# Half-precision, tile-relative one-hot construction for the edge aggregation, with a new one-hot layout and smaller edge index storage

A Trainium2 kernel in raw Bass, reviewed for correctness before it was run.

## The reference

~~~python
import numpy as np
import jax
import jax.numpy as jnp
def _softmax(x, axis=-1):
    return jax.nn.softmax(x, axis=axis)
def _gelu(x):
    return jax.nn.gelu(x, approximate=True)
def _silu(x):
    return jax.nn.silu(x)
def _sigmoid(x):
    return jax.nn.sigmoid(x)
def _layernorm(x, axis=-1, eps=1e-05):
    m = jnp.mean(x, axis=axis, keepdims=True)
    v = jnp.var(x, axis=axis, keepdims=True)
    return (x - m) / jnp.sqrt(v + eps)
def _scatter_add(tgt, idx, src, axis=0):
    return tgt.at[idx].add(src)
def _segment_sum(src, seg, n):
    return jax.ops.segment_sum(src, seg, n)
kernel_name = 'mk_gps_d1_gnn_r8_dc9ed9'
def setup_inputs(seed: int=0):
    np.random.seed(seed)
    _w = jnp.asarray
    def _rec_inputs():
        import jax
        import jax.numpy as jnp
        _gk = jax.random.key(seed)
        x = -0.0003713 + 1 * jax.random.normal(jax.random.fold_in(_gk, 1), (6250, 256), jnp.float32)
        src = jax.random.randint(jax.random.fold_in(_gk, 2), (100000,), 0, 6250, jnp.int32)
        dst = jnp.minimum((6250 * jax.random.uniform(jax.random.fold_in(_gk, 3), (100000,)) ** 2.0).astype(jnp.int32), 49999)
        _o = jnp.argsort(dst, stable=True)
        src = src[_o]
        dst = dst[_o]
        return (x, src, dst)
    x, src, dst = _rec_inputs()
    def _L0_gnn_setup():
        import jax, jax.numpy as jnp
        import numpy as np
        N_NODES = 6250
        N_EDGES = 100000
        IN_SIZE = 256
        OUT_SIZE = 256
        key = jax.random.key(seed)
        k1, k2, k3, k4, k5 = jax.random.split(key, 5)
        x = jax.random.normal(k1, (N_NODES, IN_SIZE), dtype=jnp.float32)
        bound = 1.0 / np.sqrt(IN_SIZE)
        W = jax.random.uniform(k2, (IN_SIZE, OUT_SIZE), minval=-bound, maxval=bound, dtype=jnp.float32)
        b = jax.random.uniform(k3, (OUT_SIZE,), minval=-bound, maxval=bound, dtype=jnp.float32)
        edge_src = jax.random.randint(k4, (N_EDGES,), 0, N_NODES, dtype=jnp.int32)
        edge_dst = jax.random.randint(k5, (N_EDGES,), 0, N_NODES, dtype=jnp.int32)
        return {'x': x, 'W': W, 'b': b, 'edge_src': edge_src, 'edge_dst': edge_dst}
    _L0_gnn_all = _L0_gnn_setup()
    _L0_gnn_in = {k: v for k, v in _L0_gnn_all.items() if k in ('W', 'b')}
    del _L0_gnn_all
    def _L0_mix_setup():
        import jax, jax.numpy as jnp
        import numpy as np
        D_MODEL = 256
        NUM_HEADS = 8
        DEPTH = D_MODEL // NUM_HEADS
        B, L = (32, 512)
        def _feature_map(x):
            return jax.nn.elu(x) + 1.0
        key = jax.random.key(seed)
        ks = jax.random.split(key, 9)
        sc = 1.0 / np.sqrt(D_MODEL)
        return {'x': jax.random.normal(ks[0], (B, L, D_MODEL), dtype=jnp.float32), 'wq': jax.random.normal(ks[1], (D_MODEL, D_MODEL), dtype=jnp.float32) * sc, 'bq': jnp.zeros((D_MODEL,), dtype=jnp.float32), 'wk': jax.random.normal(ks[2], (D_MODEL, D_MODEL), dtype=jnp.float32) * sc, 'bk': jnp.zeros((D_MODEL,), dtype=jnp.float32), 'wv': jax.random.normal(ks[3], (D_MODEL, D_MODEL), dtype=jnp.float32) * sc, 'bv': jnp.zeros((D_MODEL,), dtype=jnp.float32), 'wo': jax.random.normal(ks[4], (D_MODEL, D_MODEL), dtype=jnp.float32) * sc, 'bo': jnp.zeros((D_MODEL,), dtype=jnp.float32)}
    _L0_mix_all = _L0_mix_setup()
    _L0_mix_in = {k: v for k, v in _L0_mix_all.items() if k in ('wq', 'bq', 'wk', 'bk', 'wv', 'bv', 'wo', 'bo')}
    del _L0_mix_all
    def _L0_ffn_setup():
        import math
        import jax, jax.numpy as jnp
        import numpy as np
        CAPACITY_FACTOR = 1.25
        key = jax.random.key(seed)
        ks = jax.random.split(key, 5)
        B, L, D, F, E = (8, 1024, 256, 1024, 8)
        h = jax.random.normal(ks[0], (B, L, D), dtype=jnp.float32)
        gate_w = jax.random.normal(ks[1], (D, E), dtype=jnp.float32) * 0.02
        gate_b = jnp.zeros((E,), dtype=jnp.float32)
        w1 = jax.random.normal(ks[2], (E, D, F), dtype=jnp.float32) * (1.0 / math.sqrt(D))
        b1 = jnp.zeros((E, F), dtype=jnp.float32)
        w2 = jax.random.normal(ks[3], (E, F, D), dtype=jnp.float32) * (1.0 / math.sqrt(F))
        b2 = jnp.zeros((E, D), dtype=jnp.float32)
        return {'h': h, 'gate_w': gate_w, 'gate_b': gate_b, 'w1': w1, 'b1': b1, 'w2': w2, 'b2': b2}
    _L0_ffn_all = _L0_ffn_setup()
    _L0_ffn_in = {k: v for k, v in _L0_ffn_all.items() if k in ('gate_w', 'gate_b', 'w1', 'b1', 'w2', 'b2')}
    del _L0_ffn_all
    return {'x': x, 'src': src, 'dst': dst, 'L0_gnn_W': _L0_gnn_in['W'], 'L0_gnn_b': _L0_gnn_in['b'], 'L0_mix_wq': _L0_mix_in['wq'], 'L0_mix_bq': _L0_mix_in['bq'], 'L0_mix_wk': _L0_mix_in['wk'], 'L0_mix_bk': _L0_mix_in['bk'], 'L0_mix_wv': _L0_mix_in['wv'], 'L0_mix_bv': _L0_mix_in['bv'], 'L0_mix_wo': _L0_mix_in['wo'], 'L0_mix_bo': _L0_mix_in['bo'], 'L0_ffn_gate_w': _L0_ffn_in['gate_w'], 'L0_ffn_gate_b': _L0_ffn_in['gate_b'], 'L0_ffn_w1': _L0_ffn_in['w1'], 'L0_ffn_b1': _L0_ffn_in['b1'], 'L0_ffn_w2': _L0_ffn_in['w2'], 'L0_ffn_b2': _L0_ffn_in['b2']}
def reference(x, src, dst, L0_gnn_W, L0_gnn_b, L0_mix_wq, L0_mix_bq, L0_mix_wk, L0_mix_bk, L0_mix_wv, L0_mix_bv, L0_mix_wo, L0_mix_bo, L0_ffn_gate_w, L0_ffn_gate_b, L0_ffn_w1, L0_ffn_b1, L0_ffn_w2, L0_ffn_b2):
    import jax
    import jax.numpy as jnp
    def _L0_gnn_ref(x, W, b, edge_src, edge_dst):
        import jax, jax.numpy as jnp
        import numpy as np
        N_NODES = 6250
        N_EDGES = 100000
        IN_SIZE = 256
        OUT_SIZE = 256
        Wh = x @ W + b
        m = Wh[edge_src]
        summed = jax.ops.segment_sum(m, edge_dst, num_segments=N_NODES)
        deg = jax.ops.segment_sum(jnp.ones((edge_dst.shape[0],), dtype=x.dtype), edge_dst, num_segments=N_NODES)
        h = summed / jnp.maximum(deg, 1.0)[:, None]
        return h
    def _L0_mix_ref(x, wq, bq, wk, bk, wv, bv, wo, bo):
        import jax, jax.numpy as jnp
        import numpy as np
        D_MODEL = 256
        NUM_HEADS = 8
        DEPTH = D_MODEL // NUM_HEADS
        B, L = (32, 512)
        def _feature_map(x):
            return jax.nn.elu(x) + 1.0
        b, l, _ = x.shape
        q = (x @ wq + bq).reshape(b, l, NUM_HEADS, DEPTH)
        k = (x @ wk + bk).reshape(b, l, NUM_HEADS, DEPTH)
        v = (x @ wv + bv).reshape(b, l, NUM_HEADS, DEPTH)
        q = _feature_map(q)
        k = _feature_map(k)
        kv = jnp.einsum('blhd,blhe->bhde', k, v)
        k_sum = jnp.sum(k, axis=1)
        qkv = jnp.einsum('blhd,bhde->blhe', q, kv)
        normalizer = jnp.einsum('blhd,bhd->blh', q, k_sum) + 1e-06
        out = qkv / normalizer[..., None]
        out = out.reshape(b, l, D_MODEL)
        return out @ wo + bo
    def _L0_ffn_ref(h, gate_w, gate_b, w1, b1, w2, b2):
        import math
        import jax, jax.numpy as jnp
        import numpy as np
        CAPACITY_FACTOR = 1.25
        B, L, D = h.shape
        E = gate_w.shape[1]
        T = B * L
        C = max(1, math.ceil(CAPACITY_FACTOR * T / E))
        x = h.reshape(T, D)
        logits = x @ gate_w + gate_b
        probs = jax.nn.softmax(logits, axis=-1)
        idx = jnp.argmax(probs, axis=-1)
        prb = jnp.take_along_axis(probs, idx[:, None], axis=1)[:, 0]
        one_hot = jax.nn.one_hot(idx, E, dtype=jnp.float32)
        pos = (jnp.cumsum(one_hot, axis=0) * one_hot).sum(-1).astype(jnp.int32) - 1
        kept = pos < C
        pos_safe = jnp.where(kept, pos, C)
        buf = jnp.zeros((E, C, D), dtype=h.dtype).at[idx, pos_safe].set(x, mode='drop')
        hmid = jax.nn.relu(jnp.einsum('ecd,edf->ecf', buf, w1) + b1[:, None, :])
        ybuf = jnp.einsum('ecf,efd->ecd', hmid, w2) + b2[:, None, :]
        pos_g = jnp.minimum(pos, C - 1)
        y_tok = ybuf[idx, pos_g] * (prb * kept)[:, None]
        y = y_tok.reshape(B, L, D)
        y = jnp.nan_to_num(y, nan=0.0, posinf=10000.0, neginf=-10000.0)
        return y
    xn = _layernorm(x, axis=-1)
    x = x + _L0_gnn_ref(xn, L0_gnn_W, L0_gnn_b, src, dst) + _L0_mix_ref(xn[None], L0_mix_wq, L0_mix_bq, L0_mix_wk, L0_mix_bk, L0_mix_wv, L0_mix_bv, L0_mix_wo, L0_mix_bo)[0]
    x = x + _L0_ffn_ref(_layernorm(x, axis=-1)[None], L0_ffn_gate_w, L0_ffn_gate_b, L0_ffn_w1, L0_ffn_b1, L0_ffn_w2, L0_ffn_b2)[0]
    return x
_drawn_inputs = setup_inputs
def setup_inputs(seed=0):
    import zlib
    import numpy as np
    out = dict(_drawn_inputs(seed))
    spreads = {'L0_mix_bq': (0.0, 0.8),
     'L0_mix_bk': (0.0, 0.8),
     'L0_mix_bv': (0.0, 0.1),
     'L0_mix_bo': (0.0, 0.1),
     'L0_ffn_gate_b': (0.0, 0.1),
     'L0_ffn_b1': (0.0, 0.617),
     'L0_ffn_b2': (0.0, 0.438)}
    factors = {'L0_mix_wq': 5.956, 'L0_mix_wk': 3.626, 'L0_mix_wv': 2.972}
    for name, (base, spread) in spreads.items():
        noise = np.random.default_rng([zlib.crc32(name.encode()), seed]).standard_normal(out[name].shape)
        drawn = base * np.exp(spread * noise) if base else spread * noise
        out[name] = jnp.asarray(drawn.astype(out[name].dtype))
    for name, factor in factors.items():
        out[name] = (out[name] * factor).astype(out[name].dtype)
    return out
~~~

## The kernel before

This version passed the check below.

Parts that the change does not touch are left out, as marked.

~~~python
from contextlib import ExitStack
import concourse.bass as bass
from concourse import mybir
F32 = mybir.dt.float32
F16 = mybir.dt.float16
I32 = mybir.dt.int32
ALU = mybir.AluOpType
ACT = mybir.ActivationFunctionType
AX = mybir.AxisListType.X
P = 128
D = 256
DK = D // P
DX = D + 1
DC = D - 1
HEADS = 8
HD = D // HEADS
HB = P // HD
N = 6250
NT = -(-N // P)
LAST = N - (NT - 1) * P
E = 100000
EC = -(-E // P)
G = 4
RQ = 7
FIRST = 4
RING = RQ * G
TRIPS = 2
BODY = TRIPS * RQ
IDX = BODY * G
HALF = IDX // 2
EQ = -(-EC // (G * BODY)) * BODY
TURNS = EQ // BODY
ECP = EQ * G
PACK = 256
EBLK = -(-ECP // P)
OQ = 4
EARLY = 4
NB = 4
BATCHES = -(-NT // NB)
ESTG = 1024
NX = 8
F = 1024
FC = F // P
CAP = 977
SLOTS = 1024
JOBS = SLOTS // P
LO = 2048.0
ROW = D + 4
C_RSTD, C_NMR, C_PRB, C_TOK = D, D + 1, D + 2, D + 3
RB = 6
RING_X = -(-(RQ - FIRST) * G * D // DX) - 1
LAG = RQ - 2
KB = 4
HALF_B = NB // 2
TICKS = [t for t in range(RING_X, NT) if t % 3]
BEHIND = 2
T0 = 8
LEAD = 3
END = NT + BEHIND
J0 = END - T0
PLANNED = J0 + LEAD
JB = 4
FB = 4
PB = 8
GW = D + NX
BIG = 1.0e6
EPS = 1e-5
PAD_DST = 100000.0
MAGIC = 1.5 * 2.0 ** 23
def gps_block(nc, x, src, dst, gnn_w, gnn_b, wq, bq, wk, bk, wv, bv, wo, bo,
              gate_w, gate_b, w1, b1, w2, b2, out):
    table = nc.dram_tensor("table", [NT * P, 2 * D], F16).ap()
    rows = nc.dram_tensor("rows", [NX * SLOTS + P, ROW], F32).ap()
    rows_t = rows.rearrange("(s p) d -> s p d", p=P)
    x_t = x[0:(NT - 1) * P, :].rearrange("(t p) d -> t p d", p=P)
    out_t = out[0:(NT - 1) * P, :].rearrange("(t p) d -> t p d", p=P)
    w1_v = w1.rearrange("e (k p) f -> (e k) p f", p=P)
    with ExitStack() as ctx:
        def sb(name, shape, dt=F32):
            return ctx.enter_context(nc.sbuf_tensor(name, shape, dt))
        def bank(name):
            return ctx.enter_context(nc.psum_tensor(name, [P, 512], F32))
        def sem(name):
            return ctx.enter_context(nc.semaphore(name))
        w2s = sb("w2s", [P, NX * FC * D])
        tall = w2s[:, 0:NT * D].bitcast(F16).rearrange("p (t d) -> p t d", d=2 * D)
        up = NT * D
        upper = [up + 2 * ESTG]
        def upper_of(n):
            upper[0] += n
            assert upper[0] <= NX * FC * D
            return w2s[:, upper[0] - n:upper[0]]
        edges = w2s[:, up:up + 2 * ESTG]
        wks = w2s[:, up:up + DK * GW].rearrange("p (k n) -> p k n", k=DK)
        wvs = w2s[:, up + 528:up + 1040].rearrange("p (k n) -> p k n", k=DK)
        kb = w2s[:, 0:KB * D].rearrange("p (b n) -> p b n", b=KB)
        kr = w2s[:, KB * D:2 * KB * D].rearrange("p (b n) -> p b n", b=KB)
        wos = upper_of(DK * GW).rearrange("p (k n) -> p k n", k=DK)
        bks = w2s[:, up + 1040:up + 1296]
        iota_row = upper_of(P)
        bounds = upper_of(2 * NT).rearrange("p (a t) -> p a t", a=2)
        lh_row = upper_of(2 * 64)[0:1, :].rearrange("p (a t) -> p a t", a=2)
# ... lines 103 to 108 left out
        x0 = FIRST * G * D
        gathered = shared[:, 0:RING * D].bitcast(F16).rearrange("p (s d) -> p s d", d=2 * D)
        dif = shared[:, 0:NB * D].rearrange("p (b d) -> p b d", d=D)
        xall = shared[:, x0:x0 + NT * DX].rearrange("p (t d) -> p t d", d=DX)
# ... lines 113 to 129 left out
        ss = part_of(D)
        tb = part_of(D)
        xres = part_of(D)
        set0 = RING * D + DK * GW + D
        gs = shared[:, set0:set0 + DK * DX].rearrange("p (k n) -> p k n", k=DK)
        gt = shared[:, set0 + 600:set0 + 600 + DK * D].rearrange("p (k n) -> p k n", k=DK)
        ksr = shared[:, set0 + 1200:set0 + 1200 + D]
        kvt = shared[:, set0 + 1500:set0 + 1500 + DK * P].rearrange("p (k n) -> p k n", k=DK)
        early0 = NB * D
        turned_w = shared[:, early0:early0 + 2 * DK * D].rearrange("p (w k n) -> p w k n", w=2, k=DK)
        wide_b = shared[:, early0 + 2 * DK * D:early0 + 2 * DK * D + 2 * DK * P].rearrange("p (w k n) -> p w k n", w=2, k=DK)
        w_last = shared[:, early0 + 1800:early0 + 1800 + D]
        b1s = sb("b1s", [P, NX * FC])
        wqs = sb("wqs", [P, DK, D])
        wgs = sb("wgs", [P, DK, GW])
        ks = sb("ks", [P, DK, P])
        gws = sb("gws", [P, DK, NX])
        gbias = sb("gbias", [P, DK])
        gcon = sb("gcon", [P, 2, NX])
        xgs = sb("xgs", [P, NT, NX])
        std = sb("std", [P, NT])
        bqs = sb("bqs", [P, DK])
        gbs = sb("gbs", [P, NX])
        ident = sb("ident", [P, P])
        tri = sb("tri", [P, P])
        c16 = sb("c16", [P, 4, P], F16)
        zero16, ones16, tri16 = c16[:, 0, :], c16[:, 1, :], c16[:, 2, :]
        any16 = c16[:, :, :].rearrange("p a b -> p (a b)")
        expert_m8 = sb("expert_m8", [P, NX])
        eps = sb("eps", [P, 2])
        src_t = sb("src_t", [P, ECP], I32)
        dst_t = sb("dst_t", [P, ECP])
        cmin = sb("cmin", [P, EBLK])
        cmax = sb("cmax", [P, EBLK])
        chunk_id = sb("chunk_id", [P, EBLK])
        chunk_i = sb("chunk_i", [P, EBLK], I32)
        lohi = sb("lohi", [NT, 2])
        new_col = sb("new_col", [NT, 1])
        spans = sb("spans", [1, 2, 64], I32)
        words = spans[0:1, 0, :]
        rounds = spans[0:1, 1, 0:1]
        last_job = spans[0:1, 1, 1:2]
        tail_n = spans[0:1, 1, 2:3]
        planw = sb("planw", [1, PB * 2], I32)
        ends = sb("ends", [1, 3, NT], I32)
        idx = sb("idx", [P, IDX], I32)
        onehot = sb("onehot", [P, OQ, G, P], F16)
        sel_f = onehot[:, :, :, :].rearrange("p a b c -> p (a b c)").bitcast(F32)
        tile_iota = sb("tile_iota", [P, P])
        mv = sel_f[:, 0:2 * NT].rearrange("p (t a) -> p t a", a=2)
        rstd = sel_f[:, 2 * NT:3 * NT]
        iota_i = tile_iota[:, :].bitcast(I32)
        stats = sb("stats", [P, 2, NB, 6])
        deg = sb("deg", [P, 2])
        rdeg = sb("rdeg", [P, 2])
        rows_sb = sb("rows_sb", [P, RB, ROW])
        empty = rows_sb[:, 0, :]
        row_at = sb("row_at", [P, RB], I32)
        jtok = sb("jtok", [P, FB], I32)
        lg = sb("lg", [P, 5, NX])
        sc = sb("sc", [P, 12])
        oh16 = sb("oh16", [P, NX], F16)
        cnt16 = sb("cnt16", [P, NX], F16)
        rn = sb("rn", [P, 2])
        sd = sb("sd", [P, 1])
        tok = sb("tok", [P, 1])
        wts = sb("wts", [1, NX + 1])
        pend = sb("pend", [1, NX + 1])
        psel = sb("psel", [1, NX + 1])
        pst = sb("pst", [1, 3, NX + 1])
        ptmp = sb("ptmp", [1, 2, NX + 1])
        pout = sb("pout", [1, 4])
        pA = bank("pA")
        pD = bank("pD")
        pT = bank("pT")
        pQ = bank("pQ")
        pH0 = bank("pH0")
        pH1 = bank("pH1")
        pY = bank("pY")
        pX = bank("pX")
        names = """w_in wg_ok w_late w_more w_big consts iota_ok ident_ok e_src e_dst e_padded e_f32 e_ps e_copied e_bound e_bt e_lohi
          e_rowps e_row e_newps e_new e_baseps spans_ok idx_ok x_pad zeroed tab_st rows_z ln_stats ln_std ln_rs ln_xn ln_xv
# ... lines 212 to 217 left out
        S = {n: sem(n) for n in names}
        landed = [sem(f"landed{j}") for j in range(RQ)]
        x_in = [sem(f"x_in{i}") for i in range(BATCHES)]
        block = ctx.enter_context(nc.Block())
# ... lines 222 to 239 left out
        def turned(t):
            return (pD, pA)[t % 2][:, 0:D]
        def keys_ps(t):
            return (pT, pQ, pX, pY)[t % KB][:, 0:GW]
# ... lines 244 to 249 left out
        def load_plan(eng, j, k):
            top = NX * SLOTS // P if k == 0 else NX - 1
            return eng.value_load(planw[0:1, bass.ds(j % PB * 2 + k, 1)], min_val=0, max_val=top)
        @block.sync
        def _(sp):
# ... lines 255 to 264 left out
            for a, name in ((0, "e_dst"), (1, "e_src")):
                v = dst if a == 0 else src
                t = edge_f(a).bitcast(I32)
                sp.dma_start(t[:, 0:full // P // P, :], v[0:full].rearrange("(b r e) -> r b e", r=P, e=P)).then_inc(S[name], 16)
                sp.dma_start(t[0:(mid - full) // P, EBLK - 1, :], v[full:mid].rearrange("(r e) -> r e", e=P)).then_inc(S[name], 16)
# ... lines 270 to 291 left out
            for i in range(1, NX):
                sp.dma_start(rows_t[i * JOBS:(i + 1) * JOBS, :, :].rearrange("s p d -> p s d"),
                             empty.rearrange("p (a d) -> p a d", a=1).broadcast_to([P, JOBS, ROW])).then_inc(S["zeroed"], 16)
            sp.wait_ge(S["ms_ok"], 2)
            sp.dma_start(bob, bo.partition_broadcast(P)).then_inc(S["bo_in"], 16)
            sp.dma_start(xres, x_t[0, :, :]).then_inc(S["xr_in"], 16)
            def load_res(t, last=False):
# ... lines 299 to 302 left out
                else:
                    sp.dma_start(xres, x_t[bass.ds(t, 1), :, :].rearrange("t p d -> p (t d)")).then_inc(S["xr_in"], 16)
            def store_x1(t, last=False):
                sp.wait_ge(S["x1_ok"], t + 1)
# ... lines 307 to 309 left out
                else:
                    sp.dma_start(out_t[bass.ds(t, 1), :, :].rearrange("t p d -> p (t d)"),
                                 rows_sb[:, bass.ds(t % RB, 1), 0:D].rearrange("p a d -> p (a d)")).then_inc(S["row_st"], 16)
            def stored(t):
                sp.wait_ge(S["row_st"], t * 16 + 16)
                sp.sem_inc(S["row_stored"], 1)
            def load_rows(j, scattered, first=False):
# ... lines 317 to 326 left out
                sp.dma_start(jrow[:, bass.ds(j % JB, 1), :].rearrange("p a d -> p (a d)"),
                             rows_t[bass.ds(tile, 1), :, :].rearrange("t p d -> p (t d)")).then_inc(S["j_in"], 16)
            def load_weights(j, first=False):
                e = load_plan(sp, j, 1)
                for h, (used, name) in enumerate((("h0_ps", "w1a_in"), ("h1_ps", "w1b_in"))):
                    if not first:
                        sp.wait_ge(S[used], j)
                        hold(sp, "sp_hold")
                    sp.dma_start(w1b[:, h, :, :], w1_v[bass.ds(e * DK, DK), :, h * 512:h * 512 + 512].rearrange("k p f -> p k f")).then_inc(S[name], 16)
            def load_bias(j, first=False):
                e = load_plan(sp, j, 1)
                if not first:
                    sp.wait_ge(S["y_sb"], j)
                    hold(sp, "sp_hold")
                sp.dma_start(b2r, b2[bass.ds(e, 1), :].broadcast_to([P, D])).then_inc(S["b2_in"], 16)
            def load_out(e):
                sp.dma_start(w2s[:, bass.ds(e * FC * D, FC * D)].rearrange("p (c d) -> p c d", c=FC),
                             w2[bass.ds(e, 1), :, :].rearrange("e (c p) d -> p (e c) d", p=P)).then_inc(S["w_big"], 16)
            def step(t, rows=True, weights=True, bias=True, big=False):
                if not isinstance(t, int) or 1 <= t <= NT:
# ... lines 347 to 383 left out
        def _(g):
            g.memset(edges[:, 0:ESTG].bitcast(I32), int(PAD_DST)).then_inc(S["e_padded"], 1)
            g.memset(edges[:, ESTG:2 * ESTG].bitcast(I32), 0).then_inc(S["e_padded"], 1)
            g.memset(xall[:, NT - 1, 0:D], 0.0).then_inc(S["x_pad"], 1)
            g.iota(iota_i, [[1, P]], base=0, channel_multiplier=0).then_inc(S["iota_ok"], 1)
            g.iota(chunk_i[:, :], [[P, EBLK]], base=0, channel_multiplier=1).then_inc(S["iota_ok"], 1)
            g.memset(ident[:, :], 0.0).then_inc(S["consts"], 1)
# ... lines 391 to 398 left out
            g.memset(empty[:, 0:C_TOK], 0.0).then_inc(S["rows_z"], 1)
            g.memset(empty[:, C_TOK:ROW].bitcast(I32), N).then_inc(S["rows_z"], 1)
            g.wait_ge(S["consts"], 9)
            g.affine_select(out=ident[:, :], in_=ident[:, :], compare_op=ALU.not_equal, fill=1.0, base=0,
# ... lines 403 to 406 left out
            g.dma_start(rows_t[0:JOBS, :, :].rearrange("s p d -> p s d"),
                        empty.rearrange("p (a d) -> p a d", a=1).broadcast_to([P, JOBS, ROW])).then_inc(S["scat_done"], 16)
            g.dma_start(rows_t[NX * JOBS, :, :], empty).then_inc(S["fin_sc"], 16)
            for i in range(BATCHES):
                g.wait_ge(S["ln_rs"], i + 1)
                for t in batch_tiles(i)[0:HALF_B]:
                    g.tensor_scalar(xall[:, t, 0:D], xall[:, t, 0:D], mv[:, t, 0:1], rstd[:, t:t + 1],
                                    ALU.subtract, ALU.mult).then_inc(S["ln_xn"], 1)
            def pick(t, n, f):
                if n == 1:
# ... lines 417 to 460 left out
            def copy_idx(i, half):
                o = half * HALF
                g.tensor_copy(idx[:, o:o + HALF], src_t[:, bass.ds((i % TURNS) * IDX + o, HALF)]).then_inc(S["idx_ok"], 1)
            def gather(i, q, tile=None, tend=None, done_r=None):
                s = q % RQ
                first = isinstance(i, int) and i == 0
# ... lines 467 to 469 left out
                if q % RQ == 0:
                    g.wait_ge(S["idx_ok"], i * 2 + q // RQ + 1)
                    hold(g, "pool_hold")
                g.wait_ge(S["slots"], f + 1)
                hold(g, "pool_hold")
                for j in range(G):
                    g.indirect_dma_start(gathered[:, s * G + j, :], None, table[:, :],
                                         bass.IndirectOffsetOnAxis(ap=idx[:, q * G + j:q * G + j + 1], axis=0)).then_inc(landed[s], 16)
                if not (first and q == 0):
                    report((s - 1) % RQ, (i * TRIPS + (q - 1) // RQ + 1) * 16 * G)
# ... lines 480 to 506 left out
        def _(a):
            a.dma_start(wgs[:, 0, 0:D], gnn_w[0:P, :]).then_inc(S["w_in"], 16)
            a.dma_start(wgs[0:P - 1, 1, 0:D], gnn_w[P:DC, :]).then_inc(S["w_in"], 16)
            a.dma_start(wgs[P - 1:P, 1, 0:D], gnn_b.rearrange("(a n) -> a n", a=1)).then_inc(S["w_in"], 16)
            a.dma_start(w_last, gnn_w[DC:D, :].broadcast_to([P, D])).then_inc(S["w_in"], 16)
            a.dma_start(wos[:, :, 0:D], wo.rearrange("(k p) n -> p k n", p=P)).then_inc(S["w_in"], 16)
            a.dma_start(gws[:, :, :], gate_w.rearrange("(k p) n -> p k n", p=P)).then_inc(S["w_in"], 16)
# ... lines 514 to 563 left out
            def ready(t):
                a.wait_ge(S["rdeg_ok"], t + 1)
                a.sem_inc(S["act_hold"], 1)
                a.activation(ss, pA[:, 0:D], ACT.Copy, scale=rdeg[:, 0:1]).then_inc(S["ah_ok"], 1)
            def query(t, den=True):
                if isinstance(t, int) and t == 0:
# ... lines 570 to 640 left out
        def _(pe):
# ... lines 642 to 695 left out
            pe.wait_ge(S["gc_ok"], 1)
            for k in range(DK):
                pe.matmul(gp[k][:, 0:DX], zero16, any16[:, 0:DX], start=True, stop=False)
            pe.wait_ge(S["w_late"], 16 * 4)
            pe.wait_ge(S["spans_ok"], 1)
            def project(t):
                if t >= KB:
                    pe.wait_ge(S["kb_ok"], t - KB + 1)
                for k in range(DK):
                    ins = pe.matmul(keys_ps(t), xts[:, t, k, :], wks[:, k, :], start=(k == 0), stop=(k == DK - 1))
                ins.then_inc(S["k_ps"], 1)
            def sum_keys(t, b, rows_n=P, last=False):
                pe.wait_ge(S["kk_ok"], t + 1)
                for k in range(DK):
                    ins = pe.matmul(gp[k][:, 0:DX], kr[0:rows_n, b, k * P:(k + 1) * P], xall[0:rows_n, t, :], start=False, stop=last)
                ins.then_inc(S["kv_used"], 1)
            pe.sem_inc(S["kv_used"], KB)
            pe.sem_inc(S["slots"], FIRST)
            pe.sem_inc(S["oh_slots"], OQ - 1)
            with pe.register("held") as at_r, pe.register("pair") as pair_r, pe.register("now") as now_r, pe.register("last") as last_r:
                pe.reg_mov(at_r, 0)
                pe.reg_mov(pair_r, 1)
                def load_span(t):
                    return pe.value_load(words[0:1, bass.ds(t, 1)], min_val=1, max_val=EQ * NT * PACK)
                def add(f, final):
                    n = pe.snap(pair_r)
                    pe.wait_ge(S["relayed"], f + 1)
                    pe.sem_inc(S["pe_hold"], 1)
                    pe.wait_ge(S["oh_ready"], n + 1)
                    for j in range(G):
                        m = pe.matmul(pA[:, :], onehot[:, n % OQ, j, :], gathered[:, (f % RQ) * G + j, :], start=False,
                                      stop=final and j == G - 1)
                        if j == 0:
                            m.then_inc(S["oh_slots"], 1)
                        if j == G - 1:
                            m.then_inc(S["agg_done" if final else "slots"], 1)
                    pe.reg_add(pair_r, pair_r, 1)
                def sum_start(w):
                    lo = pe.snap(w // PACK)
                    pe.reg_mov(now_r, lo)
                    pe.reg_mov(last_r, lo + w % PACK - 1)
                    at_ = pe.snap(at_r)
                    with pe.If(at_ < lo):
                        with pe.Fori(at_, lo) as f:
                            pe.wait_ge(S["relayed"], f + 1)
                            pe.sem_inc(S["slots"], 1)
                        pe.sem_inc(S["pe_hold"], 1)
                    pe.matmul(pA[:, :], zero16, any16, start=True, stop=False)
                def sum_some():
                    now, last = pe.snap(now_r), pe.snap(last_r)
                    with pe.If(now < last):
                        add(now, False)
                        pe.reg_add(now_r, now_r, 1)
                        pe.sem_inc(S["pe_hold"], 1)
                def sum_rest():
                    now, last = pe.snap(now_r), pe.snap(last_r)
                    with pe.If(now < last):
                        with pe.Fori(now, last) as f:
                            add(f, False)
                        pe.sem_inc(S["pe_hold"], 1)
                    add(last, True)
                    pe.reg_mov(at_r, last)
                def query(t):
                    for m in range(DK):
                        for k in range(DK):
                            ins = pe.matmul(pQ[:, m * P:(m + 1) * P], wqs[:, k, m * P:(m + 1) * P],
                                            xts[:, bass.ds(t, 1), k, :].rearrange("p t n -> p (t n)"),
                                            start=(k == 0), stop=(k == DK - 1))
                    return ins
# ... lines 765 to 788 left out
                def expert(j):
# ... lines 790 to 793 left out
                    for c in range(FC):
                        if c % (FC // 2) == 0:
                            pe.wait_ge(S["h_sb"], j * 2 + (1 if c == 0 else 2))
                            pe.sem_inc(S["pe_hold"], 1)
                        ins = pe.matmul(pY[:, 0:D], hs[:, c, :], w2s[:, bass.ds(e * FC * D + c * D, D)], start=(c == 0), stop=(c == FC - 1))
                    ins.then_inc(S["y_ps"], 1)
                def hidden(j):
# ... lines 801 to 915 left out
        def _(v):
# ... lines 917 to 929 left out
            def edge_values(a):
                v.wait_ge(S[("e_dst", "e_src")[a]], 48)
                v.tensor_copy(edge_f(a).rearrange("p b e -> p (b e)"), edge_f(a).bitcast(I32).rearrange("p b e -> p (b e)")).then_inc(S["e_f32"], 1)
            def edge_limits():
                v.wait_ge(S["e_f32"], 2)
# ... lines 935 to 939 left out
            def edge_columns(a):
# ... lines 941 to 943 left out
                v.tensor_copy(t[:, 0:512], b0[:, :])
                v.tensor_copy(t[:, 512:ECP], b1_[:, 0:ECP - 512]).then_inc(S["e_copied"], 1)
            def moments(i):
                for j, t in enumerate(batch_tiles(i)):
                    ins = v.bn_aggr(mv[:, t, :], stats[:, i % 2, j, :])
                ins.then_inc(S["ln_stats"], 1)
            def rest(t):
                if t >= NB:
                    v.wait_ge(S["ln_lo"], t - NB + 1)
                v.wait_ge(S["ln_hi"], t + 1)
                v.tensor_tensor(dif[:, t % NB, 0:DC], xall[:, t, 0:DC], tall[:, t, 0:DC], ALU.subtract).then_inc(S["ln_dif"], 1)
            def gate_columns():
                c.mark(v.memset(new_row[:, :], 0.0))
# ... lines 957 to 979 left out
            for i in range(BATCHES):
# ... lines 981 to 984 left out
                for t in batch_tiles(i)[HALF_B:]:
                    v.tensor_scalar(xall[:, t, 0:D], xall[:, t, 0:D], mv[:, t, 0:1], rstd[:, t:t + 1],
                                    ALU.subtract, ALU.mult).then_inc(S["ln_xv"], 1)
                if i + 2 < BATCHES:
                    v.wait_ge(x_in[i + 2], 16)
# ... lines 990 to 1012 left out
            c.wait()
            spread = lambda ap: ap.rearrange("p (a n) -> p a n", a=1).broadcast_to([P, NT, NX])
            c(v.tensor_tensor(xgs[:, :, :], mv[:, :, 0:1].broadcast_to([P, NT, NX]), spread(gcon[:, 0, :]), ALU.mult))
            c(v.tensor_tensor(xgs[:, :, :], xgs[:, :, :], spread(gcon[:, 1, :]), ALU.add))
            m0 = sel_f[:, 0:NT * EBLK].rearrange("p (t b) -> p t b", b=EBLK)
            m1 = sel_f[:, 512:512 + NT * EBLK].rearrange("p (t b) -> p t b", b=EBLK)
            c(v.tensor_scalar(thr, iota_row[:, 0:NT], float(P), None, ALU.mult))
            def wide(ap):
                return ap.rearrange("p (a b) -> p a b", a=1).broadcast_to([P, NT, EBLK])
            thr_w = thr.rearrange("p (t a) -> p t a", a=1).broadcast_to([P, NT, EBLK])
            c(v.tensor_tensor(m0, wide(cmax[:, :]), thr_w, ALU.is_ge))
            ids_lo, ids_hi = lg[:, 0, 0:EBLK], lg[:, 1, 0:EBLK]
            c.mark(v.tensor_scalar(ids_lo, chunk_id[:, :], -BIG, None, ALU.add))
            c.mark(v.tensor_scalar(ids_hi, chunk_id[:, :], 1.0, None, ALU.add))
            c(v.tensor_scalar(thr, thr, float(P), None, ALU.add))
            c(v.tensor_tensor(m1, wide(cmin[:, :]), thr_w, ALU.is_lt))
            c(v.tensor_tensor(m0, m0, wide(ids_lo), ALU.mult))
            c(v.tensor_tensor(m1, m1, wide(ids_hi), ALU.mult))
            c.mark(v.tensor_reduce(bounds[:, 0, :], m0, AX, ALU.min))
            c(v.tensor_reduce(bounds[:, 1, :], m1, AX, ALU.max))
            v.sem_inc(S["e_bound"], 1)
            v.wait_ge(S["e_bt"], 1)
            c.mark(v.tensor_reduce(lohi[:, 0:1], pX[0:NT, 0:P], AX, ALU.min))
            c(v.tensor_reduce(lohi[:, 1:2], pX[0:NT, P:2 * P], AX, ALU.max))
            c(v.tensor_scalar(lohi[:, 0:1], lohi[:, 0:1], BIG, float(EC - 1), ALU.add, ALU.min))
            c(v.tensor_scalar(new_col[:, :], lohi[:, 0:1], 1.0, None, ALU.add))
            c(v.tensor_tensor(lohi[:, 1:2], lohi[:, 1:2], new_col[:, :], ALU.max))
            c.mark(v.tensor_scalar(lohi[:, 0:1], lohi[:, 0:1], 1.0 / G, -(G - 1) / (2.0 * G), ALU.mult, ALU.add))
            c(v.tensor_scalar(lohi[:, 1:2], lohi[:, 1:2], 1.0 / G, (G - 1) / (2.0 * G), ALU.mult, ALU.add))
            c(v.tensor_scalar(lohi[:, :], lohi[:, :], MAGIC, None, ALU.add))
            c(v.tensor_scalar(lohi[:, :], lohi[:, :], -MAGIC, None, ALU.add))
            v.sem_inc(S["e_lohi"], 1)
            v.wait_ge(S["e_rowps"], 1)
            c(v.tensor_copy(lh_row[0:1, :, 0:NT], pT[0:1, 0:2 * 64].rearrange("p (a t) -> p a t", a=2)[:, :, 0:NT]))
            c(v.scalar_tensor_tensor(new_row[0:1, 1:NT], lh_row[0:1, 1, 0:NT - 1], -1.0, lh_row[0:1, 0, 1:NT], ALU.add, ALU.is_gt))
            v.sem_inc(S["e_row"], 1)
            v.wait_ge(S["e_newps"], 1)
            c(v.tensor_copy(new_col[:, :], pX[0:NT, 0:1]))
            v.sem_inc(S["e_new"], 1)
            v.wait_ge(S["e_baseps"], 1)
            c(v.tensor_scalar(base_row[0:1, 0:NT], pT[0:1, 0:NT], float(EQ), None, ALU.mult))
            c.mark(v.tensor_tensor(new_row[0:1, 0:NT], lh_row[0:1, 1, 0:NT], lh_row[0:1, 0, 0:NT], ALU.subtract))
            c(v.tensor_tensor(lh_row[0:1, 0, 0:NT], lh_row[0:1, 0, 0:NT], base_row[0:1, 0:NT], ALU.add))
            c.mark(v.scalar_tensor_tensor(words[0:1, 0:NT], lh_row[0:1, 0, 0:NT], float(PACK), new_row[0:1, 0:NT], ALU.mult, ALU.add))
            c.mark(v.tensor_copy(ends[0:1, 0, :], lh_row[0:1, 0, 0:NT]))
            c.mark(v.tensor_tensor(ends[0:1, 2, :], lh_row[0:1, 0, 0:NT], new_row[0:1, 0:NT], ALU.add))
            c.mark(v.scalar_tensor_tensor(ends[0:1, 1, :], new_row[0:1, 0:NT], float(EARLY), lh_row[0:1, 0, 0:NT], ALU.min, ALU.add))
            c(v.tensor_scalar(rounds, base_row[0:1, NT - 1:NT], 1.0 / BODY, float(TURNS), ALU.mult, ALU.add))
            v.sem_inc(S["spans_ok"], 1)
            c.mark(v.tensor_copy(tile_iota[:, :], iota_row[:, :]))
            c(v.tensor_copy(tok[:, :], chunk_id[:, 0:1]))
            def keys(t, b):
                v.wait_ge(S["k_ps"], t + 1)
                c.mark(v.scalar_tensor_tensor(xgs[:, t, :], keys_ps(t)[:, D:GW], std[:, t:t + 1], xgs[:, t, :], ALU.mult, ALU.add))
                v.tensor_tensor(kb[:, b, :], keys_ps(t)[:, 0:D], bks, ALU.add).then_inc(S["kb_ok"], 1)
            def features(t, b):
                v.wait_ge(S["ke_ok"], t + 1)
                v.scalar_tensor_tensor(kr[:, b, :], kb[:, b, :], 1.0, kr[:, b, :], ALU.min, ALU.add).then_inc(S["kk_ok"], 1)
            K = {"agg_c": 2, "share_c": 1, "x1_c": 2, "route_c": 8, "place_c": 10, "tile_c": 1, "plan_c": 8, "post_c": 6}
            def part(name, t):
                return Chain(v, S[name], t * K[name])
            with v.register("pair_v") as pair_r, v.register("first") as first_r, v.register("early_end") as mid_r, v.register("end") as end_r:
                v.reg_mov(pair_r, 1)
                def one_hot(ch, wait=True):
                    n = v.snap(pair_r)
                    if wait:
                        v.wait_ge(S["oh_slots"], n)
                    v.tensor_tensor(onehot[:, n % OQ, :, :],
                                    tile_iota[:, :].rearrange("p (a n) -> p a n", a=1).broadcast_to([P, G, P]),
                                    dst_t[:, bass.ds(ch % EQ * G, G)].rearrange("p (g a) -> p g a", a=1).broadcast_to([P, G, P]),
                                    ALU.is_equal).then_inc(S["oh_ready"], 1)
                    v.reg_add(pair_r, pair_r, 1)
                def one_hots(lo, hi, wait=True):
                    with v.Fori(lo, hi) as ch:
                        one_hot(ch, wait)
                def load_ends(t):
                    v.load((first_r, mid_r, end_r), ends[0:1, :, bass.ds(t, 1)])
                def early():
                    one_hots(v.snap(first_r), v.snap(mid_r), wait=False)
                def some():
                    mid, end = v.snap(mid_r), v.snap(end_r)
                    with v.If(mid < end):
                        one_hot(mid)
                        v.reg_add(mid_r, mid_r, 1)
                        v.sem_inc(S["dve_hold"], 1)
                def late():
                    mid, end = v.snap(mid_r), v.snap(end_r)
                    with v.If(mid < end):
                        one_hots(mid, end)
                        v.sem_inc(S["dve_hold"], 1)
                def next_tile(t):
                    load_ends(t + 1)
                    v.wait_ge(S["oh_ready"], v.snap(pair_r))
                    v.sem_inc(S["dve_hold"], 1)
                    p = part("tile_c", t)
                    p(v.tensor_scalar(tile_iota[:, :], tile_iota[:, :], float(P), None, ALU.add))
                    early()
                def queries(t):
                    if not isinstance(t, int) or t > 0:
                        v.wait_ge(S["qn_ok"], t)
                        hold(v, "dve_hold")
                    v.wait_ge(S["qe_ok"], t + 1)
                    v.scalar_tensor_tensor(qf, qe, 1.0, qr, ALU.min, ALU.add).then_inc(S["qf_ok"], 1)
                def shares(t):
                    k = part("share_c", t)
                    v.wait_ge(S["qf_ok"], t + 1)
                    hold(v, "dve_hold")
                    v.wait_ge(S["dn_ok"], t + 1)
                    hold(v, "dve_hold")
                    k(v.reciprocal(qn, qn))
                    assert k.n == K["share_c"]
                    v.tensor_tensor(qn, qf, qn, ALU.mult).then_inc(S["qn_ok"], 1)
                def degrees(t):
                    k = part("agg_c", t)
                    v.wait_ge(S["agg_done"], t + 1)
                    hold(v, "dve_hold")
                    k.mark(v.tensor_scalar(deg[:, 0:1], pA[:, DC:D], 1.0, None, ALU.max))
                    k(v.tensor_scalar(deg[:, 1:2], pA[:, DC:D], 1.0, LO, ALU.max, ALU.mult))
                    assert k.n == K["agg_c"]
                    v.reciprocal(rdeg[:, :], deg[:, :]).then_inc(S["rdeg_ok"], 1)
                def combine(t):
                    v.wait_ge(S["ah_ok"], t + 1)
                    hold(v, "dve_hold")
                    v.scalar_tensor_tensor(ss, pA[:, D:2 * D], rdeg[:, 1:2], ss, ALU.mult, ALU.add).then_inc(S["s_ok"], 1)
                def residual(t):
                    v.wait_ge(S["xr_in"], t * 16 + 16)
# ... lines 1139 to 1158 left out
                def route(t):
# ... lines 1160 to 1167 left out
                    k(v.tensor_reduce(sc[:, 3:4], lg[:, 0, :], AX, ALU.max))
                    v.tensor_scalar(sc[:, 4:5], sc[:, 3:4], -1.0, None, ALU.mult).then_inc(S["nmx_ok"], 1)
                    k(v.scalar_tensor_tensor(lg[:, 2, :], lg[:, 0, :], sc[:, 3:4], expert_m8[:, :], ALU.is_ge, ALU.mult))
                    k(v.tensor_reduce(sc[:, 6:7], lg[:, 2, :], AX, ALU.min))
                    v.tensor_scalar(oh16[:, :], expert_m8[:, :], sc[:, 6:7], None, ALU.is_equal).then_inc(S["oh_ok"], 1)
                    assert k.n == K["route_c"]
                def place(t):
# ... lines 1175 to 1184 left out
                    k.mark(v.tensor_tensor(cnt16[:, :], cnt16[:, :], oh16[:, :], ALU.add))
                    k(v.tensor_scalar(sc[:, 8:9], sc[:, 6:7], float(SLOTS), float(NX * SLOTS - 1), ALU.mult, ALU.add))
                    k.mark(v.tensor_copy(rows_sb[:, t % RB, C_TOK:C_TOK + 1].bitcast(I32), tok[:, :]))
                    k.mark(v.tensor_scalar(sc[:, 9:10], sc[:, 7:8], float(CAP), BIG, ALU.is_gt, ALU.mult))
                    k(v.tensor_tensor(sc[:, 8:9], sc[:, 8:9], sc[:, 7:8], ALU.add))
                    k.mark(v.tensor_scalar(tok[:, :], tok[:, :], float(P), None, ALU.add))
                    k(v.tensor_tensor(row_at[:, bass.ds(t % RB, 1)], sc[:, 8:9], sc[:, 9:10], ALU.add))
                    assert k.n == K["place_c"], k.n
                    v.sem_inc(S["row_ok"], 1)
                def plan(j, least=float(P)):
                    k = part("plan_c", j)
                    k(v.scalar_tensor_tensor(pend[0:1, 0:NX], pX[0:1, GW + NX:GW + 2 * NX], float(CAP), pst[0:1, 0, 0:NX], ALU.min, ALU.subtract))
                    k(v.scalar_tensor_tensor(ptmp[0:1, 0, :], pend[0:1, :], least, wts[0:1, :], ALU.is_ge, ALU.mult))
                    k(v.tensor_reduce(pout[0:1, 0:1], ptmp[0:1, 0, :], AX, ALU.max))
                    k(v.tensor_scalar(psel[0:1, :], wts[0:1, :], pout[0:1, 0:1], None, ALU.is_equal))
                    k(v.tensor_tensor(ptmp[0:1, :, :], pst[0:1, 1:3, :],
                                      psel[0:1, :].rearrange("p (a n) -> p a n", a=1).broadcast_to([1, 2, NX + 1]), ALU.mult))
# ... lines 1202 to 1204 left out
                    assert k.n == K["plan_c"], k.n
                    v.tensor_copy(planw[0:1, bass.ds(j % PB * 2, 2)], pout[0:1, 2:4]).then_inc(S["plan_ok"], 1)
                def post(j):
                    k = part("post_c", j)
# ... lines 1209 to 1323 left out
_INS = ["x", "src", "dst", "L0_gnn_W", "L0_gnn_b", "L0_mix_wq", "L0_mix_bq", "L0_mix_wk", "L0_mix_bk", "L0_mix_wv", "L0_mix_bv",
        "L0_mix_wo", "L0_mix_bo", "L0_ffn_gate_w", "L0_ffn_gate_b", "L0_ffn_w1", "L0_ffn_b1", "L0_ffn_w2", "L0_ffn_b2"]
_OUTS = [((N, D), "float32")]
def kernel(**inputs):
# ... lines 1328 to 1333 left out
    for name in _INS:
        a = _np.ascontiguousarray(inputs[name])
        arrays[f"in_{name}_dram"] = a
        args.append(nc.dram_tensor(f"in_{name}_dram", a.shape, _mybir.dt.from_np(a.dtype), kind="ExternalInput").ap())
    for i, (shape, dtype) in enumerate(_OUTS):
        dt = _mybir.dt.from_np(_np.dtype(dtype))
        args.append(nc.dram_tensor(f"out_{i}_dram", shape, dt, kind="ExternalOutput").ap())
# ... lines 1341 to 1345 left out
~~~

## The change

The Vector engine builds one-hot matrices that select, for each quad of edge chunks, which of a tile's 128 nodes each edge feeds. The new version keeps the destinations relative to the current tile in fp16 (`dst_r`) and compares them with a fixed fp16 node number table (`node_no`). All three operands are then 16-bit with unit innermost step, so the compare can run in the faster 2x mode. Instead of moving an iota forward by 128 per tile, it recomputes `dst_r` from the fp32 `dst_t` once per tile. The padding value is lowered to fit fp16, and `src_t` becomes uint16 to pay for the new buffer.

~~~diff
--- before.py
+++ after.py
@@ -64,9 +64,9 @@
 PB = 8
 GW = D + NX
 BIG = 1.0e6
 EPS = 1e-5
-PAD_DST = 100000.0
+PAD_DST = 30000.0
 MAGIC = 1.5 * 2.0 ** 23
 def gps_block(nc, x, src, dst, gnn_w, gnn_b, wq, bq, wk, bk, wv, bv, wo, bo,
               gate_w, gate_b, w1, b1, w2, b2, out):
     table = nc.dram_tensor("table", [NT * P, 2 * D], F16).ap()
@@ -156,9 +156,9 @@
         zero16, ones16, tri16 = c16[:, 0, :], c16[:, 1, :], c16[:, 2, :]
         any16 = c16[:, :, :].rearrange("p a b -> p (a b)")
         expert_m8 = sb("expert_m8", [P, NX])
         eps = sb("eps", [P, 2])
-        src_t = sb("src_t", [P, ECP], I32)
+        src_t = sb("src_t", [P, ECP], mybir.dt.uint16)
         dst_t = sb("dst_t", [P, ECP])
         cmin = sb("cmin", [P, EBLK])
         cmax = sb("cmax", [P, EBLK])
         chunk_id = sb("chunk_id", [P, EBLK])
@@ -172,14 +172,16 @@
         tail_n = spans[0:1, 1, 2:3]
         planw = sb("planw", [1, PB * 2], I32)
         ends = sb("ends", [1, 3, NT], I32)
         idx = sb("idx", [P, IDX], I32)
-        onehot = sb("onehot", [P, OQ, G, P], F16)
+        onehot = sb("onehot", [P, OQ, P, G], F16)
         sel_f = onehot[:, :, :, :].rearrange("p a b c -> p (a b c)").bitcast(F32)
-        tile_iota = sb("tile_iota", [P, P])
+        dst_r = sb("dst_r", [P, ECP], F16)
+        node_no = sb("node_no", [P, P, G], F16)
+        tile_at = sb("tile_at", [P, NT])
         mv = sel_f[:, 0:2 * NT].rearrange("p (t a) -> p t a", a=2)
         rstd = sel_f[:, 2 * NT:3 * NT]
-        iota_i = tile_iota[:, :].bitcast(I32)
+        iota_i = node_no[:, :, :].rearrange("p n g -> p (n g)").bitcast(I32)[:, 0:P]
         stats = sb("stats", [P, 2, NB, 6])
         deg = sb("deg", [P, 2])
         rdeg = sb("rdeg", [P, 2])
         rows_sb = sb("rows_sb", [P, RB, ROW])
@@ -722,9 +724,9 @@
                     pe.wait_ge(S["relayed"], f + 1)
                     pe.sem_inc(S["pe_hold"], 1)
                     pe.wait_ge(S["oh_ready"], n + 1)
                     for j in range(G):
-                        m = pe.matmul(pA[:, :], onehot[:, n % OQ, j, :], gathered[:, (f % RQ) * G + j, :], start=False,
+                        m = pe.matmul(pA[:, :], onehot[:, n % OQ, :, j], gathered[:, (f % RQ) * G + j, :], start=False,
                                       stop=final and j == G - 1)
                         if j == 0:
                             m.then_inc(S["oh_slots"], 1)
                         if j == G - 1:
@@ -1058,9 +1060,11 @@
             c.mark(v.tensor_tensor(ends[0:1, 2, :], lh_row[0:1, 0, 0:NT], new_row[0:1, 0:NT], ALU.add))
             c.mark(v.scalar_tensor_tensor(ends[0:1, 1, :], new_row[0:1, 0:NT], float(EARLY), lh_row[0:1, 0, 0:NT], ALU.min, ALU.add))
             c(v.tensor_scalar(rounds, base_row[0:1, NT - 1:NT], 1.0 / BODY, float(TURNS), ALU.mult, ALU.add))
             v.sem_inc(S["spans_ok"], 1)
-            c.mark(v.tensor_copy(tile_iota[:, :], iota_row[:, :]))
+            c.mark(v.tensor_copy(node_no[:, :, :], iota_row[:, :].rearrange("p (n a) -> p n a", a=1).broadcast_to([P, P, G])))
+            c.mark(v.tensor_copy(dst_r[:, :], dst_t[:, :]))
+            c.mark(v.tensor_scalar(tile_at[:, :], iota_row[:, 0:NT], float(P), None, ALU.mult))
             c(v.tensor_copy(tok[:, :], chunk_id[:, 0:1]))
             def keys(t, b):
                 v.wait_ge(S["k_ps"], t + 1)
                 c.mark(v.scalar_tensor_tensor(xgs[:, t, :], keys_ps(t)[:, D:GW], std[:, t:t + 1], xgs[:, t, :], ALU.mult, ALU.add))
@@ -1076,11 +1080,10 @@
                 def one_hot(ch, wait=True):
                     n = v.snap(pair_r)
                     if wait:
                         v.wait_ge(S["oh_slots"], n)
-                    v.tensor_tensor(onehot[:, n % OQ, :, :],
-                                    tile_iota[:, :].rearrange("p (a n) -> p a n", a=1).broadcast_to([P, G, P]),
-                                    dst_t[:, bass.ds(ch % EQ * G, G)].rearrange("p (g a) -> p g a", a=1).broadcast_to([P, G, P]),
+                    v.tensor_tensor(onehot[:, n % OQ, :, :], node_no[:, :, :],
+                                    dst_r[:, bass.ds(ch % EQ * G, G)].rearrange("p (a g) -> p a g", a=1).broadcast_to([P, P, G]),
                                     ALU.is_equal).then_inc(S["oh_ready"], 1)
                     v.reg_add(pair_r, pair_r, 1)
                 def one_hots(lo, hi, wait=True):
                     with v.Fori(lo, hi) as ch:
@@ -1104,9 +1107,9 @@
                     load_ends(t + 1)
                     v.wait_ge(S["oh_ready"], v.snap(pair_r))
                     v.sem_inc(S["dve_hold"], 1)
                     p = part("tile_c", t)
-                    p(v.tensor_scalar(tile_iota[:, :], tile_iota[:, :], float(P), None, ALU.add))
+                    p(v.tensor_scalar(dst_r[:, :], dst_t[:, :], tile_at[:, bass.ds(t + 1, 1)], None, ALU.subtract))
                     early()
                 def queries(t):
                     if not isinstance(t, int) or t > 0:
                         v.wait_ge(S["qn_ok"], t)
~~~

## The check

The check is the build for the chip, then a run in the instruction-level simulator with its race detector on. The run must end, and the outputs must be finite and agree with the reference within bounds. The ways it can end:

A. it passes
B. a data race: two accesses to the same memory (SBUF, PSUM or DRAM) that nothing orders, a PSUM bank conflict among them
C. a semaphore race: a wait that different increments can meet, or an increment or clear that is not ordered with a wait and can change what the wait sees
D. deadlock or hang: instructions wait on each other for ever, whether the build finds the cycle, the simulator stops, or the run times out
E. NaN or inf turns up in an output or on the way
F. wrong values: finite, but they differ from the reference by more than the check allows
G. a read of memory that was never written or still holds another tile's data, or an access out of bounds
H. the build refuses the kernel: no space, an operand or instruction that the hardware rules do not allow, or a check of the builder such as low-precision accumulation
I. the chip stops the program with an error

## The review, before the run

**Numerics of the relative compare.** `dst_r` is recomputed each tile as `dst_t - 128*(t+1)` in fp32, then rounded to fp16.
- Integers up to 2048 in magnitude are exact, so in-tile values 0..127 are exact. Larger magnitudes round only to other large values, so no outside edge can land in 0..127.
- The pad 30000 is 16·1875, and 128t is a multiple of 16. Every pad value, from 30000 down to 23856, is exact and finite. The old 100000 would have overflowed fp16.
- The pad still exceeds the largest threshold, 6272. `cmin` and `cmax` therefore give the same bounds as before.

**Layout.** `onehot[:, n % OQ, :, :]` is now [node, g]. `node_no` holds n for all four g, and `dst_r` is broadcast over nodes with g innermost. PE reads `onehot[:, n % OQ, :, j]`, which is node-major at a step of 4 elements, with the partition still the edge. Chunk j pairs with `gathered[:, (f % RQ) * G + j, :]` as before. The slot is still 512 contiguous elements and `sel_f` still has 1024 words, so `m0` and `m1` (up to 855) fit.

**Order on `dst_r`.** Only DVE touches it. `next_tile` first runs `v.wait_ge(S["oh_ready"], v.snap(pair_r))`, so every earlier compare that reads `dst_r` has completed. The rewrite goes through `p(...)`, one step against `"tile_c": 1`, so it completes before `early()`. For tile 0 the copies are `c.mark`ed and closed by `c(v.tensor_copy(tok...))`.

**Reading `dst_t` in setup.** `edge_columns` writes it in two copies, the second with `e_copied`. Its call site is left out. The edge staging shares bytes with `wks`, which puts the call before the key phase. The many `c(...)` waits on later DVE instructions, before the `dst_r` copy, close the read-after-write. All 784 columns are written (512 + 272).

**Tile index.** The old iota moved forward incrementally and the new code uses an absolute t+1. `load_ends(t + 1)` and the `tile_c` base t already require sequential t and t+1 ≤ 48. `tile_at` has 49 columns, so the access is in bounds.

**`iota_i` alias.** It is now the first 512 bytes of `node_no`, which holds 1024. It is overwritten at the same DVE point where `tile_iota` was, so its order is unchanged. `iota_row` is still intact there, as the old copy read it at the same place.

**`onehot` slots and semaphores.** `oh_ready` is still incremented once per pair. `oh_slots` starts at 3 and is incremented by the j = 0 matmul. Pair 5 rewrites pair 1's slot only after pair 2's first matmul. Neither count changes, so no new deadlock or semaphore race appears on them.

**`src_t` as uint16.** Sources are at most 6249. The fp32-to-uint16 copy out of PSUM writes SBUF, so the 4-byte PSUM write rule does not apply. The GpSimd copy to int32 `idx` widens exactly.

**Space.** `dst_r` adds 1568 bytes and `src_t` gives back 1568. `node_no` replaces `tile_iota` at +512, and `tile_at` adds 196, a net of about 708 bytes per partition. The visible small tensors come to about 28.9 KB, and `w2s` is 65.5 KB. If `shared` ends with `xall` it is about 66.8 KB, and a separate fp32 `xts` would be about 50.2 KB. That is about 211.4 KB before the change. The Trainium skill's SBUF page gives about 208 KiB usable, 212992 bytes. The change then fits by under 1 KB, and still fits if tensors are padded to 32 bytes. The hidden allocations leave some doubt.

**Operand legality.** The all-fp16 compare has three 3-D patterns, with 8-byte-aligned dynamic starts. The strided stationary operand is within the column-step range on the skill's tensor engine page.

**Least trusted place.** `tile_at[:, bass.ds(t + 1, 1)]` is a pointer scalar at a register-held offset on DVE, and no visible DVE instruction has one. `b1s`, holding all experts' biases, suggests a run-time-indexed bias elsewhere, but that code is not shown. A refusal there or for space is the main way to fail.

Chances: A 0.79, B 0.03, C 0.005, D 0.01, E 0.01, F 0.03, G 0.02, H 0.10, I 0.005.

Forecast: A.

## The result

The version passed the check. It also gave the right result on a Trainium2 chip.

## An earlier try

An earlier version of this change produced NaN or inf:

~~~text
NonfiniteError: dst_r has 45056 nonfinite elements, 68.75%
~~~

From that version to this one:

~~~diff
--- before.py
+++ after.py
@@ -59,19 +59,19 @@
 END = NT + BEHIND
 J0 = END - T0
 PLANNED = J0 + LEAD
 JB = 4
 FB = 4
 PB = 8
 GW = D + NX
 BIG = 1.0e6
 EPS = 1e-5
-PAD_DST = 100000.0
+PAD_DST = 30000.0
 MAGIC = 1.5 * 2.0 ** 23
 def gps_block(nc, x, src, dst, gnn_w, gnn_b, wq, bq, wk, bk, wv, bv, wo, bo,
               gate_w, gate_b, w1, b1, w2, b2, out):
     table = nc.dram_tensor("table", [NT * P, 2 * D], F16).ap()
     rows = nc.dram_tensor("rows", [NX * SLOTS + P, ROW], F32).ap()
     rows_t = rows.rearrange("(s p) d -> s p d", p=P)
     x_t = x[0:(NT - 1) * P, :].rearrange("(t p) d -> t p d", p=P)
     out_t = out[0:(NT - 1) * P, :].rearrange("(t p) d -> t p d", p=P)
     w1_v = w1.rearrange("e (k p) f -> (e k) p f", p=P)
~~~

## Which parts matter

Each of these was run through the same check:

- the change without its part at lines 68 to 68 (from `PAD_DST = 100000.0`) of the kernel before: produced NaN or inf ("NonfiniteError: dst_r has 45056 nonfinite elements, 68.75%")
- the change without its part at lines 160 to 160 (from `src_t = sb("src_t", [P, ECP], I32)`) of the kernel before: was refused by the build ("AssertionError: ran out of SBUF while allocating tensor rows_sb (dt.float32[128, 6, 260]); need 6240B, have 5752B (base=223592, top=229344) /   line 1344, in kernel: gps_block(nc, *args) /   line 187, in gps_block: rows_sb = sb("rows_sb", [P, RB, ROW])")
- the change without its part at lines 726 to 726 (from `m = pe.matmul(pA[:, :], onehot[:, n % OQ, j, :], gathered[:, (f % RQ) `) of the kernel before: was refused by the build ("AssertionError: matmul output partition dimension mismatch: expected 4 (lhsT free dimension), but got 128 /   line 642, in gps_block: @block.tensor /   line 862, in _: sum_some()")

## Why

**Padding value.** This is the line that separates the earlier try from the version that passed. ECP is 784, so `dst_t` holds 128 × 784 = 100352 entries, of which 352 are padding.

With `PAD_DST = 100000.0`, the fp16 `dst_r` cannot hold the padding. Even on tile 48 the value is 100000 − 6144 = 93856, above fp16's largest finite value, 65504. Both the earlier try and the run without that line stopped with "dst_r has 45056 nonfinite elements, 68.75%".

The count locates the read. One compare reads four columns, 512 values, broadcast over 128 nodes: 65536 elements. Infinite elements number 352 × 128 = 45056, so the refused read was the compare on the last quad, columns 780 to 783, which holds every pad.

An infinity equals no node number, so the one-hot itself might still have been right. The check rejects the nonfinite operand, and no run shows the result beyond that point.

30000 stays finite on every tile, from 30000 down to 23856. It also lies above the highest threshold, 49 × 128 = 6272, and never falls in 0..127.

**Rounding.** `p(v.tensor_scalar(dst_r[:, :], dst_t[:, :], tile_at[:, bass.ds(t + 1, 1)], None, ALU.subtract))` starts each time from fp32 `dst_t` and rounds only the difference. In-tile values 0..127 are exact, and magnitudes beyond 2048 round only to other large values.

Updating `dst_r` in place by −128, as the old iota was updated by +128, would have kept the first rounding. Node 6145 becomes 6144 in fp16 and would land in the wrong row (not run).

**Rewriting `dst_r`.** DVE is its only user. `v.wait_ge(S["oh_ready"], v.snap(pair_r))` waits for all earlier compares, and the rewrite is the one `p(...)` step of `"tile_c": 1`, ahead of `early()`. Without the `p(...)` step, no printed wait would order the next compare after the rewrite. Whether another wait also covers the earlier compares depends on where `next_tile` is called, which is not printed. Neither was run. `Chain` itself is not printed.

**Layout.** The writer produces [node, g], and PE reads `onehot[:, n % OQ, :, j]`. The old index `j, :` was refused with "expected 4 (lhsT free dimension), but got 128", so the build catches this slip.

**Space.** Keeping `src_t` at int32 was refused at `rows_sb`: "need 6240B, have 5752B". uint16 returns 1568 bytes, which leaves 7320 there and at most 1080 after `rows_sb`. The printed allocations after it add up to 600 bytes unpadded, so at most about 480 remain, even if the lines left out allocate nothing more. Sources are at most 6249, so uint16 loses nothing.

**Counts.** The increments and waits on `oh_ready`, `oh_slots` and `tile_c` are unchanged; the setup chain `c` gains two `c.mark` steps. `oh_slots` starts at 3, so pair 5 (the slot of pair 1) waits for pair 2's first matmul.

**Not settled.** No run removed an ordering wait or moved the tile index, and no timing is shown. The call sites of `next_tile` and `edge_columns` are not printed; that they are placed correctly rests on the pass.

## On a chip

A simulator pass alone does not show what the chip does when DVE reads its own earlier writes: the Trainium skill's page on VectorE performance modes reports that a per-partition scalar, or the tail of a tile, written by one Vector instruction can be read stale by the next without a semaphore. Here the chip run gave the right result, which agrees with the `p(...)` and `c(...)` steps in the code. Whether the all-16-bit compare runs faster is not shown.

## The review in hindsight

The forecast was right. The deciding step was the numerics paragraph: it noted that "The old 100000 would have overflowed fp16", and checked that 30000 stays finite down to 23856 and above 6272. The earlier try failed on exactly that value. Its point that `dst_r` is computed from fp32 before rounding closed the other numeric risk.

The space estimate held up better than its hedges suggested. The review gave a margin "under 1 KB" by supposing sizes for `shared` and `xts`. From the refused run, the margin comes to at most about 480 bytes. The printed limit, top=229344, is not the review's 212992. The two roughly agree if a 16 KiB scratch lies below the first tensor, which no run shows.

The named least trusted place, the pointer scalar at a register-held offset, built and ran. The review also showed every pad to be exact in fp16. That is true but more than the compare and the bounds use: they rest on the pad being finite, outside 0..127 and above the thresholds.

## What to carry to other kernels

When a buffer is narrowed to fp16, follow its sentinel and padding values as well as its data: here a padding value that could match no node still failed the check, because it became infinite as an operand. When a nonfinite count is reported, divide it by the broadcast factor; 45056 / 128 = 352 named the padding at once. When new buffers are paid for by narrowing an old one, count the bytes up to the last allocation, since this change does not fit without the `src_t` saving.
